# A change to a kernel

A Trainium2 kernel in Tile for eight cores. Each change is traced through the code before it is run; then its result is given, and at the end why.

## The inputs

From the reference program:

~~~python
kernel_name = 'mk_macaron_d1_jaxref_r4_3ccc56'
~~~

The reference program's inputs, by name, type and shape, before any split over the cores:

~~~text
L0_attn_x: bfloat16 [8, 512, 256]
L0_attn_wq_w: bfloat16 [256, 256]
L0_attn_wk_w: bfloat16 [256, 256]
L0_attn_wv_w: bfloat16 [256, 256]
L0_attn_q_norm_w: bfloat16 [256]
L0_attn_k_norm_w: bfloat16 [256]
L0_attn_alpha_w: bfloat16 [1, 16384]
L0_attn_theta_w: bfloat16 [1, 16384]
L0_attn_eta_w: bfloat16 [1, 16384]
L0_attn_mem_w0: bfloat16 [512, 256]
L0_attn_mem_w1: bfloat16 [256, 512]
L0_attn_mem_ln_w: bfloat16 [256]
L0_ffn_router_w: bfloat16 [256, 8]
L0_ffn_router_b: bfloat16 [8]
L0_ffn_sw1: bfloat16 [256, 512]
L0_ffn_sb1: bfloat16 [512]
L0_ffn_sw2: bfloat16 [512, 256]
L0_ffn_sb2: bfloat16 [256]
L0_ffn_rw1: bfloat16 [8, 256, 512]
L0_ffn_rb1: bfloat16 [8, 512]
L0_ffn_rw2: bfloat16 [8, 512, 256]
L0_ffn_rb2: bfloat16 [8, 256]
~~~

## The kernel

This version passes the check below. Parts that the changes do not touch are left out, as marked.

~~~python
from concourse import mybir
from concourse.masks import make_identity
BF = mybir.dt.bfloat16
F32 = mybir.dt.float32
I32 = mybir.dt.int32
ALU = mybir.AluOpType
ACT = mybir.ActivationFunctionType
AX = mybir.AxisListType.X
G8 = [list(range(8))]
AXES = ("core_a", "core_b", "hbm")
NCH = 8
MAGIC = 1585592812.0 + 30000.0
RP, RQ, RC = 3.335, 5.0016, 0.375
def input_shard_spec():
    return {
        "L0_attn_x": (AXES, None, None),
        "L0_attn_mem_w0": (AXES, None),
        "L0_attn_mem_w1": (None, AXES),
    }
def kernel(tc, ins, outs):
    nc = tc.nc
    out = outs[0]
    I = lambda n: ins["L0_" + n][:]
    V, S, P, T = nc.vector, nc.scalar, nc.gpsimd, nc.tensor
    with tc.sbuf_pool(name="const", bufs=1) as cp, tc.sbuf_pool(name="wk", bufs=1) as wk, \
            tc.sbuf_pool(name="wk2", bufs=2) as wk2, tc.sbuf_pool(name="sm", bufs=2) as sm, \
            tc.psum_pool(name="ps", bufs=1) as pp:
        UPT = ["hps", "ysum"]
        def ct(shape, dt, name):
            return cp.tile(shape, dt, name=name)
# ... lines 31 to 53 left out
        def load_w(nm):
            nc.sync.dma_start(out=wraw[nm][:], in_=I(f"attn_w{nm}_w").rearrange("(k p) h -> p k h", p=128))
        for e in range(9):
            s1 = I("ffn_rw1")[e] if e < 8 else I("ffn_sw1")
            s2 = I("ffn_rw2")[e] if e < 8 else I("ffn_sw2")
            nc.sync.dma_start(out=w1[e][:], in_=s1.rearrange("(k p) h -> p k h", p=128))
            nc.sync.dma_start(out=w2[e][:], in_=s2.rearrange("(k p) h -> p k h", p=128))
# ... lines 61 to 76 left out
        V.memset(onesD[:], 1.0 / 256)
        onesf = ct([128, 128], F32, "onesf")
        V.memset(onesf[:], 1.0)
        ones1 = ct([1, 128], BF, "ones1")
        V.memset(ones1[:], 1.0)
        hm = ct([128, 2, 128], F32, "hm")
        V.memset(hm[:], 0.0)
        V.memset(hm[0:64, 0, :], 1.0)
        V.memset(hm[64:128, 1, :], 1.0)
        mhalf = ct([128, 1], F32, "mhalf")
        V.memset(mhalf[:], -0.5)
        phalf = ct([128, 1], F32, "phalf")
        V.memset(phalf[:], 0.5)
        def rsq(dst, src, scale, eps, n):
            tmp = sm.tile([128, n], F32, name=f"rsq{n}")
            V.tensor_scalar(out=tmp[:], in0=src, scalar1=scale, scalar2=eps, op0=ALU.mult, op1=ALU.add)
            P.tensor_tensor(out=dst, in0=tmp[:], in1=mhalf[:].broadcast_to((128, n)), op=ALU.pow)
        class Cyc:
            def __init__(self, tags):
                self.tags, self.i = tags, 0
            def __call__(self, shape, dt, name):
                self.i += 1
                return pp.tile(shape, dt, name=name, tag=self.tags[self.i % len(self.tags)])
        pro_up, pro_dn = Cyc(["bu0", "bu1", "hps"]), Cyc(["ysum"])
        k0_ps, k1_ps = Cyc(["misc"]), Cyc(["yp0"])
        def tp(dst, src, k, m, q=pro_dn):
            t_ = q([128, 512], BF, "tpp")
            T.transpose(t_[0:m, 0:k], src, ident[0:k, 0:k])
            V.tensor_copy(dst, t_[0:m, 0:k])
        b1 = ct([128, 36], F32, "b1")
        wT = {nm: ct([128, 2, 256], BF, f"w{nm}T") for nm in ("q", "k", "v")}
        lnM = ct([128, 2], F32, "lnM0")
        nbc = ct([128, 2, 256], F32, "nbc")
        Wb = wk2.tile([128, 512], BF, name="Wb")
        M = wk2.tile([128, 512], F32, name="M")
        def prep_w(nm):
            for a in range(2):
                t_ = pro_dn([128, 256], BF, "tpp")
                for b in range(2):
                    T.transpose(t_[:, 128 * b:128 * b + 128], wraw[nm][:, b, 128 * a:128 * a + 128], ident[:])
                V.tensor_copy(wT[nm][:, a, :], t_[:])
        def prep_misc():
            tp(lnM[:], lnraw[:], 2, 128)
            nps = pro_dn([128, 512], F32, "nps")
            T.matmul(nps[:], lhsT=ones1[:], rhs=nraw[:].rearrange("o a d -> o (a d)"), start=True, stop=True)
            V.tensor_copy(nbc[:].rearrange("p a d -> p (a d)"), nps[:])
        def prep_mem():
            for k in range(2):
                tp(Wb[:, 64 * k:64 * k + 64], m0raw[:, 128 * k:128 * k + 128], 64, 128)
                dupw = sm.tile([128, 2, 64], BF, name="dupw")
                P.tensor_copy(dupw[:], m1raw[:, k, :].unsqueeze(1).broadcast_to((128, 2, 64)))
                tp(Wb[:, 256 + 128 * k:384 + 128 * k], dupw[:].rearrange("p a b -> p (a b)"), 128, 128)
            P.tensor_copy(Wb[:, 128:256], m1raw[:].rearrange("p a b -> p (a b)"))
            P.tensor_copy(M[:], Wb[:])
        xTs = ct([128, 4, 2, 128], BF, "xTs")
        wE = [ct([128, 9], F32, f"wE{j}") for j in range(4)]
        def ln_a(X):
            st = sm.tile([128, 6], F32, name="st")
            V.bn_stats(out=st[:], in_=X)
            mv = sm.tile([128, 2], F32, name="mv")
            V.bn_aggr(out=mv[:], in_=st[:])
            rstd = sm.tile([128, 1], F32, name="rstd")
            rsq(rstd[:], mv[:, 1:2], 1.0, 1e-5, 1)
            return mv, rstd
        def ln_b(X, mv, rstd):
            nmr = sm.tile([128, 1], F32, name="nmr")
            V.scalar_tensor_tensor(out=nmr[:], in0=mv[:, 0:1], scalar=-1.0, in1=rstd[:], op0=ALU.mult, op1=ALU.mult)
            hi = sm.tile([128, 256], BF, name="hi")
            V.tensor_scalar(out=hi[:], in0=X, scalar1=rstd[:], scalar2=nmr[:], op0=ALU.mult, op1=ALU.add)
            return nmr, hi
        def pre(j, X, acc, up, dn, tail=False, fast=False):
# ... lines 148 to 150 left out
            xf = wk.tile([128, 256], F32, name="xf")
            lo = wk.tile([128, 256], BF, name="lo")
            if fast:
                S.activation(xf[:], X, ACT.Identity, bias=nmr[:], scale=rstd[:])
                V.tensor_tensor(out=lo[:], in0=xf[:], in1=hi[:], op=ALU.subtract)
            else:
                P.tensor_scalar(out=xf[:], in0=X, scalar1=rstd[:], scalar2=nmr[:], op0=ALU.mult, op1=ALU.add)
# ... lines 158 to 167 left out
            xl = wk.tile([128, 2, 128], BF, name="xl")
# ... lines 169 to 173 left out
            for k in range(2):
                T.matmul(lgp[:], lhsT=xl[:, k, :], rhs=rw[:, k, :], start=False, stop=False)
            T.matmul(lgp[:], lhsT=ones1[:], rhs=rbr[:], start=False, stop=True)
            yield
            lg = sm.tile([128, 8], F32, name="lg")
            V.tensor_copy(lg[:], lgp[:])
            mx = sm.tile([128, 8], F32, name="mx")
            V.max(out=mx[:], in_=lg[:])
            d = sm.tile([128, 8], F32, name="d")
            V.tensor_scalar(out=d[:], in0=lg[:], scalar1=mx[:, 0:1], scalar2=None, op0=ALU.subtract)
            yield
            th = sm.tile([128, 8], F32, name="th")
            S.activation(th[:], d[:], ACT.Tanh, scale=0.5)
            yield
            den = sm.tile([128, 8], F32, name="den")
            V.tensor_scalar(out=den[:], in0=th[:], scalar1=-1.0, scalar2=1.0, op0=ALU.mult, op1=ALU.add)
            V.reciprocal(den[:], den[:])
            ex = sm.tile([128, 8], F32, name="ex")
            V.scalar_tensor_tensor(out=ex[:], in0=th[:], scalar=1.0, in1=den[:], op0=ALU.add, op1=ALU.mult)
            sme = sm.tile([128, 1], F32, name="sme")
            V.reduce_sum(out=sme[:], in_=ex[:], axis=AX)
            V.reciprocal(sme[:], sme[:])
            V.scalar_tensor_tensor(out=ex[:], in0=lg[:], scalar=mx[:, 1:2], in1=ex[:], op0=ALU.is_ge, op1=ALU.mult)
            w = wE[j]
            V.memset(w[:, 8:9], 0.5)
            V.tensor_scalar(out=w[:, 0:8], in0=ex[:], scalar1=sme[:], scalar2=0.5, op0=ALU.mult, op1=ALU.mult)
            wb = sm.tile([128, 9], BF, name="wb")
# ... lines 201 to 204 left out
            wTs = sm.tile([9, 128], BF, name="wTs")
            V.tensor_copy(wTs[:], wTp[0:9, :])
            yield
            bp = dn([128, 256], F32, "bp")
            T.matmul(bp[:], lhsT=wTs[:], rhs=b2[:], start=True, stop=True)
            V.tensor_tensor(out=acc, in0=bp[:], in1=X, op=ALU.add)
            yield
        def up_u(j, e, up, tag):
            u_ = up([128, 4, 128], F32, "up")
            for m in range(4):
                for k in range(2):
                    T.matmul(u_[:, m, :], lhsT=w1[e][:, k, 128 * m:128 * m + 128], rhs=xTs[:, j, k, :], start=(k == 0), stop=(k == 1))
            h1 = wk2.tile([128, 4, 128], BF, name="h1", tag=tag)
            for m in range(4):
                S.activation(h1[:, m, :], u_[:, m, :], ACT.Gelu, bias=b1[:, 4 * e + m:4 * e + m + 1])
            return h1
        def dn_u(e, h1, dn):
            d_ = dn([128, 256], F32, "dn")
            for m in range(4):
                T.matmul(d_[:], lhsT=h1[:, m, :], rhs=w2[e][:, m, :], start=(m == 0), stop=(m == 3))
            return d_
        def acc_u(j, e, d_, acc, fin):
            V.scalar_tensor_tensor(out=(fin if e == 8 else acc), in0=d_[:], scalar=wE[j][:, e:e + 1], in1=acc, op0=ALU.mult, op1=ALU.add)
        def experts(j, acc, fin, up, dn, tag="h1"):
            h1 = up_u(j, 0, up, tag)
            for e in range(9):
                yield "P"
                hn = up_u(j, e + 1, up, tag) if e < 8 else None
                d_ = dn_u(e, h1, dn)
                h1 = hn
                yield "D"
                acc_u(j, e, d_, acc, fin)
        def run(g):
            for _ in g:
                pass
        nrm_all = [ct([128, 8, 1], F32, f"nrm{t}") for t in range(NCH)]
        dln_all = [ct([128, 8, 2], F32, f"dln{t}") for t in range(NCH)]
        kk_all = [ct([128, 2048], BF, f"kka{t}") for t in range(NCH)]
        kT_all = [t_[:, 0:1024].rearrange("p (k R n) -> p k R n", k=2, R=8) for t_ in kk_all]
        ktm_all = [t_[:, 1024:2048].rearrange("p (b d) -> p b d", b=4) for t_ in kk_all]
        yr = [ct([128, 8, 128], BF, f"yr{t}") for t in range(2)]
        dyT_all = [ct([128, 2, 8, 64], BF, f"dyTa{t}") for t in range(2)]
# ... lines 247 to 250 left out
        fX = [kk_all[j][:].rearrange("p (R d) -> p R d", R=8) for j in range(4)]
        shared = [t_[:] for t_ in nrm_all + dln_all + kk_all + yr + dyT_all + dytm_all + sc_all + [fW0, fW1]]
        X1 = ct([128, 4, 256], F32, "X1")
        ktm = ct([128, 4, 256], BF, "ktm")
        kTo = ct([128, 8, 2, 64], BF, "kTo")
        VK = ct([128, 8, 2, 64], F32, "VK")
# ... lines 257 to 262 left out
        with tc.collective(replica_groups=G8, shared_outs=shared, sems=70) as cc:
            semi = [0]
            def bc(dst, src, acq, **kw):
                s_ = cc.sems[semi[0]]
                semi[0] += 1
                n = cc.remote_dma_broadcast_einops(dst, src, remote_sem=s_, **kw)
                cc.wait_inc(s_, n, acquire=[acq])
            def rms_a(nm, j, dn):
                ps = dn([128, 256], F32, "pj")
                for k in range(2):
                    T.matmul(ps[:], lhsT=xn2Ts[:, j, k, :], rhs=wT[nm][:, k, :], start=(k == 0), stop=(k == 1))
                th = wk.tile([128, 256], F32, name="pth")
                S.activation(th[:], ps[:], ACT.Tanh, scale=0.5)
                return ps, th
            def rms_b(ps, th):
                u = sm.tile([128, 256], F32, name="pu_")
                V.scalar_tensor_tensor(out=u[:], in0=th[:], scalar=1.0, in1=ps[:], op0=ALU.add, op1=ALU.mult)
                return u
            def rms_c(u):
                ms = sm.tile([128, 1], F32, name="ms")
                jk = wk.tile([128, 256], BF, name="junk")
                S.activation(jk[:], u[:], ACT.Square, accum_out=ms[:])
                return ms
            def rms_d(ms):
                r = sm.tile([128, 1], F32, name="pr")
                rsq(r[:], ms[:], 1.0 / 256, 4e-6, 1)
                return r
            def rms_e(widx, r, u, dst):
                V.scalar_tensor_tensor(out=dst, in0=u[:], scalar=r[:], in1=nbc[:, widx, :], op0=ALU.mult, op1=ALU.mult)
            def kv_block(j, up, dn):
                X = X1[:, j, :]
# ... lines 294 to 298 left out
                for k in range(2):
                    T.transpose(tp_[:, k, :], hi[:, 128 * k:128 * k + 128], ident[:])
                S.copy(xn2Ts[:, j], tp_[:])
                yield "D"
                dots = sm.tile([128, 3], F32, name="dots")
                for i in range(3):
                    junk = sm.tile([128, 256], BF, name="junk2")
                    V.scalar_tensor_tensor(out=junk[:], in0=hi[:], scalar=1.0, in1=aw[:, i, :], op0=ALU.mult, op1=ALU.mult, accum_out=dots[:, i:i + 1])
                yield "P"
                ps, th = rms_a("k", j, dn)
# ... lines 309 to 314 left out
                for h in range(2):
                    T.matmul(dps[:, h, :], lhsT=hm[:, h, :], rhs=dots[:], start=True, stop=True)
                ps = kps[:, 0:256].rearrange("p (a b) -> p a b", b=128)
                for k in range(2):
                    for kk in range(2):
                        T.matmul(ps[:, k, :], lhsT=wT["v"][:, kk, 128 * k:128 * k + 128], rhs=xn2Ts[:, j, kk, :], start=(kk == 0), stop=(kk == 1))
                th = wk.tile([128, 2, 128], F32, name="vth")
                S.activation(th[:], ps, ACT.Tanh, scale=0.5)
                yield "XD"
                r = rms_d(ms)
                sc = sm.tile([128, 2, 3], F32, name="sc")
                V.tensor_copy(sc[:], dps)
                scs = sm.tile([128, 2, 2], F32, name="scs")
                V.tensor_copy(scs[:], sc[:, :, 0:2])
                bc(sc_all[j][:], scs[:].rearrange("p h i -> p (h i)"), sc_all[j][:], repeat="R p f -> S p R f")
                vv = wk.tile([128, 2, 128], F32, name="vv")
# ... lines 331 to 333 left out
                for h in range(2):
                    t = 2 * j + h
                    bc(ktm_all[t], ktm[64 * h:64 * h + 64, j, :], ktm_all[t], repeat="R (a b) f -> S (R a) b f", sizes=dict(b=4))
                yield "P"
                t_ = up([128, 2, 128], BF, "tpk")
                for k in range(2):
                    T.transpose(t_[:, k, :], ktm[:, j, 128 * k:128 * k + 128], ident[:])
                S.copy(kTo[:, 2 * j:2 * j + 2].rearrange("p c k n -> p k c n"), t_[:].rearrange("p k (c n) -> p k c n", n=64))
                yield "XD"
                for h in range(2):
                    t = 2 * j + h
                    bc(kT_all[t], kTo[:, t], kT_all[t], repeat="R p k f -> S p k R f")
                for k in range(2):
                    V.scalar_tensor_tensor(out=VK[:, 2 * j:2 * j + 2, k, :], in0=vv[:, k, :].rearrange("p (c n) -> p c n", n=64), scalar=0.5, in1=kTo[:, 2 * j:2 * j + 2, k, :], op0=ALU.mult, op1=ALU.subtract)
                yield 'XD'
                be = sm.tile([128, 4], F32, name="be")
                V.reduce_sum(out=be[:], in_=sc_all[j][:].rearrange("p R c -> p c R"), axis=AX)
                yield "P"
                tht = sm.tile([128, 4], F32, name="tht")
                S.activation(tht[:], be[:], ACT.Tanh, scale=0.5 / 8)
                tht2 = sm.tile([128, 2], F32, name="tht2")
                S.activation(tht2[:], sc[:, :, 2], ACT.Tanh, scale=0.5)
                yield "XD"
                tv = tht[:].rearrange("p (h i) -> p i h", i=2)
# ... lines 358 to 361 left out
            def q_block(j, up, dn):
# ... lines 363 to 371 left out
                qb = sm.tile([128, 256], BF, name="qb")
                V.tensor_copy(qb[:], qtm[:, j, :])
                P.tensor_tensor(out=qtm[:, j, :], in0=qtm[:, j, :], in1=X1[:, j, :], op=ALU.add)
                yield "P"
                t_ = up([128, 2, 128], BF, "tpq")
                for k in range(2):
                    T.transpose(t_[:, k, :], qb[:, 128 * k:128 * k + 128], ident[:])
                S.copy(qT[:, j], t_[:])
            NK = 11
            class Thread:
                def __init__(self, gens):
                    self.gens, self.i, self.kind = gens, 0, None
                    self.win = -1
                    self.fresh()
                def fresh(self):
                    if self.i < len(self.gens):
                        self.g, self.kind, self.need = self.gens[self.i]
                    else:
                        self.g, self.kind, self.need = None, None, None
                def ready(self, cls=None):
                    if self.g is None or (self.need is not None and not done[self.need]):
                        return False
                    if "X" in self.kind and self.win == cur[0]:
                        return False
                    return cls is None or cls in self.kind
                def step(self):
                    self.win = cur[0]
                    try:
                        self.kind = next(self.g)
                        self.need = None
                    except StopIteration:
                        done[self.i_name()] = True
                        self.i += 1
                        self.fresh()
                def i_name(self):
                    return self.names[self.i]
            done = {}
            cur = [0]
            def window():
                cur[0] += 1
            def thread(items):
                for n, _, _, _ in items:
                    done.setdefault(n, False)
                th_ = Thread.__new__(Thread)
                th_.names = [n for n, _, _, _ in items]
                Thread.__init__(th_, [(g, k, need) for _, g, k, need in items])
                return th_
            def pump(th_, cls=None, n=1):
                for _ in range(n):
                    if not th_.ready(cls):
                        return
                    th_.step()
            def finish(name, *ths):
                while not done[name]:
                    window()
                    for th_ in ths:
                        if not done[name]:
                            pump(th_)
            bg_up, bg_dn, bg_k = Cyc(["bu0"]), Cyc(["bd"]), Cyc(["bu1"])
            def blk(j):
                return X1[:, j, :]
            p_ps = Cyc(["misc", "yp0"])
            tp(b1[:], b1raw[:], 36, 128)
            for j in range(4):
# ... lines 436 to 466 left out
            E = None
            Sx = lnS = None
            clip = None
            HAs = hps = None
            def b2_(a):
                return a.unsqueeze(1).broadcast_to((128, 2, 64))
            def st64(n):
                return wk.tile([128, 64], F32, name=n)
            for t in range(NCH):
                be_ = beta[:, t:t + 1]
                et_ = eta[:, t:t + 1]
                ct_ = cth[:, t:t + 1]
                last = t == NCH - 1
                kTt = kT_all[t]
                if t == 0:
                    hps = pp.tile([128, 512], F32, name="hps", tag="hps")
                    for h in range(2):
                        for k in range(2):
                            T.matmul(hps[64 * h:64 * h + 64, 0:256], lhsT=Wb[:, 64 * k:64 * k + 64], rhs=kTt[:, k, 4 * h:4 * h + 4, :].rearrange("p b n -> p (b n)"), start=(k == 0), stop=(k == 1))
                    Hc = hps[:, 0:256]
                else:
                    Hs = wk2.tile([128, 256], F32, name="Hs")
                    V.scalar_tensor_tensor(out=Hs[:], in0=hgp[:], scalar=clip[:], in1=HAs[:], op0=ALU.mult, op1=ALU.add)
                    Hc = Hs[:]
                    Wn = wk2.tile([128, 512], BF, name="Wb")
                    V.scalar_tensor_tensor(out=Wn[:, 256:512], in0=gp[:, 256:512], scalar=clip[:], in1=A[:, 256:512], op0=ALU.mult, op1=ALU.add)
                tT = wk2.tile([128, 256], F32, name="tT")
                S.activation(tT[:], Hc, ACT.Tanh, scale=0.5)
                uT = wk2.tile([128, 256], BF, name="uT")
                V.scalar_tensor_tensor(out=uT[:], in0=tT[:], scalar=1.0, in1=Hc, op0=ALU.add, op1=ALU.mult)
                W1T = Wb if t == 0 else Wn
                ysend = wk2.tile([128, 8, 2, 64], BF, name="ysend")
                yps = []
                for h in range(2):
                    yp = pp.tile([128, 2, 256], F32, name=f"yp{h}", tag=f"yp{h}")
                    yps.append(yp)
                    for k in range(2):
                        T.matmul(yp[:, k, :], lhsT=W1T[64 * h:64 * h + 64, 256 + 128 * k:384 + 128 * k], rhs=uT[64 * h:64 * h + 64, :], start=True, stop=True)
                if t > 0:
                    cG = wk2.tile([128, 512], F32, name="cG")
                    S.activation(cG[:, 0:256], gp[:, 0:256], ACT.Copy, scale=clip[:])
                for h in range(2):
                    o_ = ysend[:, 4 * h:4 * h + 4].rearrange("p b k n -> p k b n")
                    i_ = yps[h][:].rearrange("p k (b n) -> p k b n", n=64)
                    if h == 0:
                        S.mul(o_, i_, 0.5)
                        if t > 0:
                            S.activation(cG[:, 256:512], gp[:, 256:512], ACT.Copy, scale=clip[:])
                    else:
                        V.tensor_scalar(out=o_, in0=i_, scalar1=0.5, scalar2=None, op0=ALU.mult)
                bc(yr[t % 2][:], ysend[:].rearrange("p b k n -> p b (k n)"), yr[t % 2][:], rearrange="R p S f -> S p R f")
                if t > 0:
                    V.tensor_tensor(out=Wn[:, 0:256], in0=A[:, 0:256], in1=cG[:, 0:256], op=ALU.add)
                    lnN = sm.tile([128, 2], F32, name="lnN")
                    V.scalar_tensor_tensor(out=lnN[:], in0=red[:], scalar=clip[:], in1=lnA[:], op0=ALU.mult, op1=ALU.add)
                    lnSn = sm.tile([128, 2], F32, name="lnSn")
                    if E is None:
                        V.tensor_scalar(out=lnSn[:], in0=red[:], scalar1=clip[:], scalar2=None, op0=ALU.mult)
                    else:
                        V.scalar_tensor_tensor(out=lnSn[:], in0=red[:], scalar=clip[:], in1=lnE[:], op0=ALU.mult, op1=ALU.add)
                    lnS, Wb, lnM = lnSn, Wn, lnN
                hps2 = pp.tile([128, 512], F32, name="hps2", tag="hps")
                Hp = hps2[:, 0:256]
# ... lines 530 to 533 left out
                sps = pp.tile([128, 512], F32, name="sps", tag="misc")
                sps3 = pp.tile([128, 512], F32, name="sps3", tag="yp1")
                S1, S2, S3 = sps[:, 0:64], sps3[:, 64:128], sps3[:, 0:64]
                T.matmul(S1, lhsT=ones2b[:], rhs=epsr[:], start=True, stop=False)
                t2 = wk2.tile([128, 256], F32, name="t2")
                S.activation(t2[:], Hp, ACT.Tanh, scale=0.5)
                Hsb = wk2.tile([128, 256], F32, name="Hsb")
                S.copy(Hsb[:], Hp)
                cln = sm.tile([128, 2], F32, name="cln")
                V.tensor_scalar(out=cln[:], in0=lnM[:], scalar1=ct_, scalar2=None, op0=ALU.mult)
                L2 = sm.tile([128, 2], F32, name="L2")
                V.tensor_tensor(out=L2[:], in0=cln[:], in1=lnM[:], op=ALU.mult)
                ncln = sm.tile([128, 2], F32, name="ncln")
                V.tensor_scalar(out=ncln[:], in0=cln[:], scalar1=-1.0, scalar2=None, op0=ALU.mult)
                LA = wk.tile([128, 2, 64], F32, name="LA")
                L2b = wk.tile([128, 2, 128], BF, name="L2b")
                cVK = wk.tile([128, 2, 64], F32, name="cVK")
                for k in range(2):
                    V.tensor_scalar(out=LA[:, k, :], in0=VK[:, t, k, :], scalar1=cln[:, k:k + 1], scalar2=None, op0=ALU.mult)
                    S.activation(L2b[:, k, :], onesD[:], ACT.Copy, scale=L2[:, k:k + 1])
                if t > 0:
                    Mn = wk2.tile([128, 512], F32, name="M")
                    P.tensor_tensor(out=Mn[:], in0=A[:], in1=cG[:], op=ALU.add)
                    if E is None:
                        Sn = cG
                    else:
                        Sn = wk2.tile([128, 512], F32, name="Sn")
                        P.tensor_tensor(out=Sn[:], in0=E[:], in1=cG[:], op=ALU.add)
                    Sx, M = Sn, Mn
                window()
                pump(Et, 'D')
                sg = wk2.tile([128, 256], F32, name="sg")
                V.tensor_scalar(out=sg[:], in0=t2[:], scalar1=0.5, scalar2=0.5, op0=ALU.mult, op1=ALU.add)
                htm = wk2.tile([128, 4, 2, 64], BF, name="htm")
# ... lines 568 to 572 left out
                ysum = pp.tile([128, 512], F32, name="ysum", tag="ysum")
# ... lines 574 to 576 left out
                y2 = wk.tile([128, 2, 64], BF, name="y2")
                S.activation(y2[:], yv, ACT.Square)
                lay = wk.tile([128, 2, 64], BF, name="lay")
                V.tensor_tensor(out=lay[:], in0=LA[:], in1=yv, op=ALU.mult)
                T.matmul(S1, lhsT=onesD[:], rhs=y2[:, 0, :], start=False, stop=False)
                T.matmul(S1, lhsT=onesD[:], rhs=y2[:, 1, :], start=False, stop=True)
                for k in range(2):
                    T.matmul(S2, lhsT=L2b[:, k, :], rhs=y2[:, k, :], start=(k == 0), stop=(k == 1))
                for k in range(2):
                    T.matmul(S3, lhsT=onesD[:], rhs=lay[:, k, :], start=(k == 0), stop=(k == 1))
                L2y = wk.tile([128, 2, 64], F32, name="L2y")
                for k in range(2):
                    S.activation(L2y[:, k, :], yv[:, k, :], ACT.Copy, scale=L2[:, k:k + 1])
                S.activation(cVK[:], VK[:, t], ACT.Copy, scale=ct_)
                window()
                pump(Et, "P")
                pump(Kt, "P")
                z0, q1, q2, q3, r = map(st64, ("z0", "q1", "q2", "q3", "r"))
                V.tensor_scalar(out=z0[:].bitcast(I32), in0=S1.bitcast(I32), scalar1=-0.5, scalar2=MAGIC, op0=ALU.mult, op1=ALU.add)
                V.tensor_tensor(out=q1[:], in0=z0[:], in1=z0[:], op=ALU.mult)
                V.scalar_tensor_tensor(out=q2[:], in0=q1[:], scalar=-1.0 / (RC * RC), in1=S1, op0=ALU.mult, op1=ALU.mult)
                V.scalar_tensor_tensor(out=q3[:], in0=q2[:], scalar=RP, in1=q2[:], op0=ALU.add, op1=ALU.mult)
                V.scalar_tensor_tensor(out=r[:], in0=q3[:], scalar=RQ, in1=z0[:], op0=ALU.add, op1=ALU.mult)
                p_, r2, q_, r3, t_ = map(st64, ("p_", "r2", "q_", "r3", "t_"))
                u1 = wk.tile([128, 2, 64], F32, name="u1")
                u2 = wk.tile([128, 2, 64], F32, name="u2")
                V.tensor_tensor(out=p_[:], in0=r[:], in1=S2, op=ALU.mult)
                V.tensor_tensor(out=r2[:], in0=r[:], in1=r[:], op=ALU.mult)
                P.tensor_tensor(out=u2[:], in0=LA[:], in1=b2_(r[:]), op=ALU.mult)
                V.tensor_tensor(out=q_[:], in0=p_[:], in1=S3, op=ALU.subtract)
                V.tensor_tensor(out=r3[:], in0=r2[:], in1=r[:], op=ALU.mult)
                V.tensor_tensor(out=u1[:], in0=L2y[:], in1=b2_(r2[:]), op=ALU.mult)
                V.tensor_tensor(out=t_[:], in0=q_[:], in1=r3[:], op=ALU.mult)
                V.tensor_tensor(out=u1[:], in0=u2[:], in1=u1[:], op=ALU.subtract)
                v_ = wk.tile([128, 2, 64], F32, name="v_")
                V.tensor_tensor(out=v_[:], in0=b2_(t_[:]), in1=yv, op=ALU.mult)
                dyT = wk.tile([128, 2, 64], BF, name="dyT")
                V.tensor_tensor(out=dyT[:], in0=v_[:], in1=u1[:], op=ALU.add)
                dva, dma = dyT_all[t % 2], dytm_all[t % 2]
                bc(dva[:], dyT[:], dva[:], repeat="R p k f -> S p k R f")
                tpd = pp.tile([128, 512], BF, name="tpd", tag="misc")
                for k in range(2):
                    T.transpose(tpd[0:64, 128 * k:128 * k + 128], dyT[:, k, :], ident[:])
                dytm = wk.tile([64, 256], BF, name="dytm")
                S.copy(dytm[:], tpd[0:64, 0:256])
                bc(dma[:], dytm[:], dma[:], repeat="R (a b) f -> S (R a) b f", sizes=dict(b=4))
                a_ = wk2.tile([128, 4, 64], F32, name="a_")
                V.scalar_tensor_tensor(out=a_[:], in0=sgv, scalar=1.0, in1=htm[:, :, 0, :], op0=ALU.subtract, op1=ALU.mult)
                ds = wk2.tile([128, 4, 64], F32, name="ds")
                P.tensor_tensor(out=ds[:], in0=sgv, in1=a_[:], op=ALU.subtract)
                P.tensor_copy(htm[:, :, 1, :], htm[:, :, 0, :])
                window()
# ... lines 629 to 631 left out
                yh = wk.tile([128, 2, 64], F32, name="yh")
                V.tensor_tensor(out=yh[:], in0=b2_(r[:]), in1=yv, op=ALU.mult)
                dsend = sm.tile([128, 2], F32, name="dsend")
                e1 = wk.tile([128, 2, 64], F32, name="e1")
                for k in range(2):
                    V.scalar_tensor_tensor(out=e1[:, k, :], in0=yh[:, k, :], scalar=ncln[:, k:k + 1], in1=cVK[:, k, :], op0=ALU.mult, op1=ALU.add)
                for k in range(2):
                    e2 = wk.tile([128, 64], F32, name="e2")
                    V.scalar_tensor_tensor(out=e2[:], in0=e1[:, k, :], scalar=1.0, in1=yh[:, k, :], op0=ALU.mult, op1=ALU.mult, accum_out=dsend[:, k:k + 1])
                bc(dln_all[t][:], dsend[:], dln_all[t][:], repeat="R p f -> S p R f")
                if t > 0:
                    E = wk.tile([128, 512], F32, name="E")
                    S.activation(E[:], Sx[:], ACT.Copy, scale=et_)
                dhp = pp.tile([128, 2, 256], F32, name="dhp", tag="yp0")
                dh = dhp[:, 0, :].rearrange("p (b n) -> p b n", n=64)
# ... lines 647 to 650 left out
                dH = wk2.tile([128, 4, 64], BF, name="dH")
                V.tensor_tensor(out=dH[:], in0=dh, in1=ds[:], op=ALU.mult)
                gp = pp.tile([128, 512], F32, name="gp", tag="ysum")
                nsend = sm.tile([128, 1], F32, name="nsend")
                jk = wk2.tile([128, 256], BF, name="gjunk")
                for k in range(2):
                    for b in range(4):
                        T.matmul(gp[:, 128 + 64 * k:192 + 64 * k], lhsT=dma[:, b, 128 * k:128 * k + 128], rhs=htm[:, b, 0, :], start=(b == 0), stop=(b == 3))
                for k in range(2):
                    for b in range(4):
                        T.matmul(gp[:, 64 * k:64 * k + 64], lhsT=ktm_all[t][:, b, 128 * k:128 * k + 128], rhs=dH[:, b, :], start=(b == 0), stop=(b == 3))
                S.activation(jk[:], gp[:, 0:256], ACT.Square, accum_out=nsend[:])
                bc(nrm_all[t][:], nsend[:], nrm_all[t][:], repeat="R p f -> S p R f")
                red = sm.tile([128, 2], F32, name="red")
                V.reduce_sum(out=red[:], in_=dln_all[t][:].rearrange("p R c -> p c R"), axis=AX)
                dq = sm.tile([128, 1], F32, name="dq")
                dqj = sm.tile([128, 2], F32, name="dqj")
                V.scalar_tensor_tensor(out=dqj[:], in0=red[:], scalar=1.0, in1=red[:], op0=ALU.mult, op1=ALU.mult, accum_out=dq[:])
                A = wk2.tile([128, 512], F32, name="A")
                if t == 0:
                    S.activation(A[:], M[:], ACT.Copy, scale=be_)
                else:
                    V.scalar_tensor_tensor(out=A[:], in0=M[:], scalar=be_, in1=E[:], op0=ALU.mult, op1=ALU.add)
                if not last:
                    Gb = wk2.tile([128, 128], BF, name="Gb")
                    S.copy(Gb[:], gp[:, 0:128])
                tps = pp.tile([128, 32], F32, name="tps", tag="misc")
                T.matmul(tps[:, 8:9], lhsT=onesf[:], rhs=dq[:], start=True, stop=True)
                if not last:
                    if t in (3, 5):
                        finish("k%d" % (t // 2 + 1), Kt, Et)
                    kTn = kT_all[t + 1]
                    hps = pp.tile([128, 512], F32, name="hps", tag="hps")
                    def hmm(src, dst):
                        for h in range(2):
                            for k in range(2):
                                T.matmul(dst[64 * h:64 * h + 64, :], lhsT=src[:, 64 * k:64 * k + 64], rhs=kTn[:, k, 4 * h:4 * h + 4, :].rearrange("p b n -> p (b n)"), start=(k == 0), stop=(k == 1))
                if not last:
                    Ab = wk2.tile([128, 128], BF, name="Ab")
                    V.tensor_copy(Ab[:], A[:, 0:128])
                    hmm(Ab, hps[:, 0:256])
                    HAs = wk2.tile([128, 256], F32, name="HAs")
                    S.copy(HAs[:], hps[:, 0:256])
                if not last:
                    hgp = pp.tile([128, 256], F32, name="hgp", tag="yp1")
                    hmm(Gb, hgp[:])
                T.matmul(tps[:, 0:8], lhsT=onesf[:], rhs=nrm_all[t][:].rearrange("p R c -> p (R c)"), start=True, stop=True)
                for b in range(4):
                    T.matmul(gp[:, 256:512], lhsT=htm[:, b].rearrange("p a n -> p (a n)"), rhs=dma[:, b, :], start=(b == 0), stop=(b == 3))
                lnA = sm.tile([128, 2], F32, name="lnA")
                if t == 0:
                    E = lnE = None
                    V.tensor_scalar(out=lnA[:], in0=lnM[:], scalar1=be_, scalar2=None, op0=ALU.mult)
                else:
                    lnE = sm.tile([128, 2], F32, name="lnE")
# ... lines 706 to 709 left out
                pump(Et, "P")
                pump(Kt, None, 2)
                tot = sm.tile([128, 1], F32, name="tot")
                V.reduce_sum(out=tot[:], in_=tps[:, 0:9], axis=AX)
                P.tensor_tensor(out=tot[:], in0=tot[:], in1=phalf[:], op=ALU.pow)
                V.tensor_scalar(out=tot[:], in0=tot[:], scalar1=1e-6, scalar2=1.0, op0=ALU.add, op1=ALU.max)
                clip = sm.tile([128, 1], F32, name="clip")
                V.reciprocal(clip[:], tot[:])
            Wn = wk2.tile([128, 512], BF, name="Wb")
            V.scalar_tensor_tensor(out=Wn[:], in0=gp[:], scalar=clip[:], in1=A[:], op0=ALU.mult, op1=ALU.add)
            lnN = sm.tile([128, 2], F32, name="lnN")
            V.scalar_tensor_tensor(out=lnN[:], in0=red[:], scalar=clip[:], in1=lnA[:], op0=ALU.mult, op1=ALU.add)
            Wb, lnM = Wn, lnN
            bc(fW0[:], Wb[:, 0:128].rearrange("p (k n) -> p k n", k=2), fW0[:], repeat="R p k f -> S p k R f")
            bc(fW1[:], Wb[0:64, 256:512], fW1[:], repeat="R (a b) f -> S (R a) b f", sizes=dict(b=4))
# ... lines 725 to 727 left out
            t_up, t_dn = Cyc(["bu0", "bu1"]), Cyc(["bd", "yp1"])
            r_all = Cyc(["misc", "ysum", "hps", "yp0"])
            X2 = qtm
            def read(j, r_ps):
# ... lines 732 to 735 left out
                th = wk2.tile([128, 4, 128], F32, name="qth")
                S.activation(th[:], hp[:], ACT.Tanh, scale=0.5)
                yield
                uq = wk2.tile([128, 4, 128], BF, name="uq")
# ... lines 740 to 744 left out
                jk = wk.tile([128, 256], BF, name="junk")
                ms = sm.tile([128, 1], F32, name="ms")
                S.activation(jk[:], yq[:], ACT.Square, accum_out=ms[:])
                yield
                ysb = X1[:, j, :]
# ... lines 750 to 758 left out
            lnd = wk.tile([128, 2, 128], F32, name="lnd")
            lnp = pp.tile([128, 512], F32, name="lnp", tag="misc")
            for k in range(2):
                V.tensor_scalar(out=lnd[:, k, :], in0=ident[:], scalar1=lnM[:, k:k + 1], scalar2=None, op0=ALU.mult)
                T.matmul(lnp[:, 128 * k:128 * k + 128], lhsT=onesf[:], rhs=lnd[:, k, :], start=True, stop=True)
            lnb = wk.tile([128, 256], F32, name="lnb")
            V.tensor_copy(lnb[:], lnp[:, 0:256])
            run(rd[0])
            run(rd[1])
            for j in range(4):
                xo = sm.tile([128, 256], BF, name="xo")
                X, fin = blk(j), xo[:]
                h1 = up_u(j, 0, t_up, "h1")
                for e in range(9):
                    hn = up_u(j, e + 1, t_up, "h1" if e % 2 else "h1b") if e < 8 else None
                    d_ = dn_u(e, h1, t_dn)
                    V.scalar_tensor_tensor(out=(fin if e == 8 else X), in0=d_[:], scalar=wE[j][:, e:e + 1], in1=X, op0=ALU.mult, op1=ALU.add)
                    h1 = hn
                    if e == 1 and j < 2:
# ... lines 778 to 781 left out
~~~

## The check

Each version is built for the chip and then run in the instruction-level simulator with its race detector on. The run must end, and the outputs must be finite and agree with the reference within bounds. A version can fail by a data race, a semaphore race, a deadlock, NaN or inf, wrong values, a read of memory that it has not written, or a refusal by the build. The simulator fills memory that was never written with NaN and refuses most reads of bytes that still belong to an earlier tile. Tile gives a tile its slot at its first write; tiles of one tag take their slots in the order in which the code first writes them, while other ready work may be reordered; a deadlock over slots is found when the kernel is built.

## Change 1, to the kernel above

~~~diff
--- before.py
+++ after.py
@@ -22,7 +22,7 @@
     out = outs[0]
     I = lambda n: ins["L0_" + n][:]
     V, S, P, T = nc.vector, nc.scalar, nc.gpsimd, nc.tensor
-    with tc.sbuf_pool(name="const", bufs=1) as cp, tc.sbuf_pool(name="wk", bufs=1) as wk, \
+    with nc.allow_low_precision(reason="per-partition partial sums rounded once to bf16"), tc.sbuf_pool(name="const", bufs=1) as cp, tc.sbuf_pool(name="wk", bufs=1) as wk, \
             tc.sbuf_pool(name="wk2", bufs=2) as wk2, tc.sbuf_pool(name="sm", bufs=2) as sm, \
             tc.psum_pool(name="ps", bufs=1) as pp:
         UPT = ["hps", "ysum"]
@@ -77,9 +77,11 @@
         V.memset(onesD[:], 1.0 / 256)
         onesf = ct([128, 128], F32, "onesf")
         V.memset(onesf[:], 1.0)
+        onesb = ct([128, 128], BF, "onesb")
+        V.memset(onesb[:], 1.0)
         ones1 = ct([1, 128], BF, "ones1")
         V.memset(ones1[:], 1.0)
-        hm = ct([128, 2, 128], F32, "hm")
+        hm = ct([128, 2, 128], BF, "hm")
         V.memset(hm[:], 0.0)
         V.memset(hm[0:64, 0, :], 1.0)
         V.memset(hm[64:128, 1, :], 1.0)
@@ -237,7 +239,7 @@
         def run(g):
             for _ in g:
                 pass
-        nrm_all = [ct([128, 8, 1], F32, f"nrm{t}") for t in range(NCH)]
+        nrm_all = [ct([128, 8, 2], BF, f"nrm{t}") for t in range(NCH)]
         dln_all = [ct([128, 8, 2], F32, f"dln{t}") for t in range(NCH)]
         kk_all = [ct([128, 2048], BF, f"kka{t}") for t in range(NCH)]
         kT_all = [t_[:, 0:1024].rearrange("p (k R n) -> p k R n", k=2, R=8) for t_ in kk_all]
@@ -300,7 +302,7 @@
                     T.transpose(tp_[:, k, :], hi[:, 128 * k:128 * k + 128], ident[:])
                 S.copy(xn2Ts[:, j], tp_[:])
                 yield "D"
-                dots = sm.tile([128, 3], F32, name="dots")
+                dots = sm.tile([128, 3], BF, name="dots")
                 for i in range(3):
                     junk = sm.tile([128, 256], BF, name="junk2")
                     V.scalar_tensor_tensor(out=junk[:], in0=hi[:], scalar=1.0, in1=aw[:, i, :], op0=ALU.mult, op1=ALU.mult, accum_out=dots[:, i:i + 1])
@@ -486,37 +488,41 @@
                     Hc = hps[:, 0:256]
                 else:
                     Hs = wk2.tile([128, 256], F32, name="Hs")
-                    V.scalar_tensor_tensor(out=Hs[:], in0=hgp[:], scalar=clip[:], in1=HAs[:], op0=ALU.mult, op1=ALU.add)
                     Hc = Hs[:]
+                tT = wk2.tile([128, 256], F32, name="tT")
+                uT = wk2.tile([128, 256], BF, name="uT")
+                ysend = wk2.tile([128, 8, 2, 64], BF, name="ysend")
+                hv = [slice(0, 128), slice(128, 256)]
+                for c in hv:
+                    if t > 0:
+                        V.scalar_tensor_tensor(out=Hs[:, c], in0=hgp[:, c], scalar=tot[:], in1=HAs[:, c], op0=ALU.divide, op1=ALU.add)
+                    S.activation(tT[:, c], Hc[:, c], ACT.Tanh, scale=0.5)
+                if t > 0:
+                    clip = sm.tile([128, 1], F32, name="clip")
+                    V.reciprocal(clip[:], tot[:])
                     Wn = wk2.tile([128, 512], BF, name="Wb")
                     V.scalar_tensor_tensor(out=Wn[:, 256:512], in0=gp[:, 256:512], scalar=clip[:], in1=A[:, 256:512], op0=ALU.mult, op1=ALU.add)
-                tT = wk2.tile([128, 256], F32, name="tT")
-                S.activation(tT[:], Hc, ACT.Tanh, scale=0.5)
-                uT = wk2.tile([128, 256], BF, name="uT")
-                V.scalar_tensor_tensor(out=uT[:], in0=tT[:], scalar=1.0, in1=Hc, op0=ALU.add, op1=ALU.mult)
                 W1T = Wb if t == 0 else Wn
-                ysend = wk2.tile([128, 8, 2, 64], BF, name="ysend")
                 yps = []
-                for h in range(2):
-                    yp = pp.tile([128, 2, 256], F32, name=f"yp{h}", tag=f"yp{h}")
+                for ci, c in enumerate(hv):
+                    V.scalar_tensor_tensor(out=uT[:, c], in0=tT[:, c], scalar=1.0, in1=Hc[:, c], op0=ALU.add, op1=ALU.mult)
+                    yp = pp.tile([128, 2, 2, 2, 64], F32, name=f"yp{ci}", tag=f"yp{ci}")
                     yps.append(yp)
-                    for k in range(2):
-                        T.matmul(yp[:, k, :], lhsT=W1T[64 * h:64 * h + 64, 256 + 128 * k:384 + 128 * k], rhs=uT[64 * h:64 * h + 64, :], start=True, stop=True)
+                    for h in range(2):
+                        for k in range(2):
+                            T.matmul(yp[:, h, :, k, :], lhsT=W1T[64 * h:64 * h + 64, 256 + 128 * k:384 + 128 * k], rhs=uT[64 * h:64 * h + 64, c].rearrange("p (b n) -> p b n", n=64), start=True, stop=True)
                 if t > 0:
                     cG = wk2.tile([128, 512], F32, name="cG")
-                    S.activation(cG[:, 0:256], gp[:, 0:256], ACT.Copy, scale=clip[:])
-                for h in range(2):
-                    o_ = ysend[:, 4 * h:4 * h + 4].rearrange("p b k n -> p k b n")
-                    i_ = yps[h][:].rearrange("p k (b n) -> p k b n", n=64)
-                    if h == 0:
-                        S.mul(o_, i_, 0.5)
-                        if t > 0:
-                            S.activation(cG[:, 256:512], gp[:, 256:512], ACT.Copy, scale=clip[:])
-                    else:
-                        V.tensor_scalar(out=o_, in0=i_, scalar1=0.5, scalar2=None, op0=ALU.mult)
+                    S.activation(cG[:, 0:128], g0[:, 0:128], ACT.Copy, scale=clip[:])
+                ysv = ysend[:].rearrange("p (h c b) k n -> p c h (b k n)", h=2, c=2)
+                i_ = [yp[:].rearrange("p h b k n -> p h (b k n)") for yp in yps]
+                V.tensor_scalar(out=ysv[:, 0], in0=i_[0], scalar1=0.5, scalar2=None, op0=ALU.mult)
+                S.mul(ysv[:, 1], i_[1], 0.5)
+                if t > 0:
+                    S.activation(cG[:, 128:512], gp[:, 128:512], ACT.Copy, scale=clip[:])
                 bc(yr[t % 2][:], ysend[:].rearrange("p b k n -> p b (k n)"), yr[t % 2][:], rearrange="R p S f -> S p R f")
                 if t > 0:
-                    V.tensor_tensor(out=Wn[:, 0:256], in0=A[:, 0:256], in1=cG[:, 0:256], op=ALU.add)
+                    V.tensor_tensor(out=Wn[:, 0:128], in0=A[:, 0:128], in1=cG[:, 0:128], op=ALU.add)
                     lnN = sm.tile([128, 2], F32, name="lnN")
                     V.scalar_tensor_tensor(out=lnN[:], in0=red[:], scalar=clip[:], in1=lnA[:], op0=ALU.mult, op1=ALU.add)
                     lnSn = sm.tile([128, 2], F32, name="lnSn")
@@ -560,6 +566,7 @@
                         Sn = wk2.tile([128, 512], F32, name="Sn")
                         P.tensor_tensor(out=Sn[:], in0=E[:], in1=cG[:], op=ALU.add)
                     Sx, M = Sn, Mn
+                    V.tensor_tensor(out=Wn[:, 128:256], in0=A[:, 128:256], in1=cG[:, 128:256], op=ALU.add)
                 window()
                 pump(Et, 'D')
                 sg = wk2.tile([128, 256], F32, name="sg")
@@ -592,24 +599,25 @@
                 pump(Et, "P")
                 pump(Kt, "P")
                 z0, q1, q2, q3, r = map(st64, ("z0", "q1", "q2", "q3", "r"))
+                r2, sr, p2, p4, b_, t_ = map(st64, ("r2", "sr", "p2", "p4", "b_", "t_"))
+                u1 = wk.tile([128, 2, 64], F32, name="u1")
+                u2 = wk.tile([128, 2, 64], F32, name="u2")
                 V.tensor_scalar(out=z0[:].bitcast(I32), in0=S1.bitcast(I32), scalar1=-0.5, scalar2=MAGIC, op0=ALU.mult, op1=ALU.add)
+                V.reciprocal(r2[:], S1)
                 V.tensor_tensor(out=q1[:], in0=z0[:], in1=z0[:], op=ALU.mult)
                 V.scalar_tensor_tensor(out=q2[:], in0=q1[:], scalar=-1.0 / (RC * RC), in1=S1, op0=ALU.mult, op1=ALU.mult)
+                V.tensor_tensor(out=p2[:], in0=r2[:], in1=S2, op=ALU.mult)
                 V.scalar_tensor_tensor(out=q3[:], in0=q2[:], scalar=RP, in1=q2[:], op0=ALU.add, op1=ALU.mult)
+                V.tensor_tensor(out=sr[:], in0=r2[:], in1=S3, op=ALU.mult)
                 V.scalar_tensor_tensor(out=r[:], in0=q3[:], scalar=RQ, in1=z0[:], op0=ALU.add, op1=ALU.mult)
-                p_, r2, q_, r3, t_ = map(st64, ("p_", "r2", "q_", "r3", "t_"))
-                u1 = wk.tile([128, 2, 64], F32, name="u1")
-                u2 = wk.tile([128, 2, 64], F32, name="u2")
-                V.tensor_tensor(out=p_[:], in0=r[:], in1=S2, op=ALU.mult)
-                V.tensor_tensor(out=r2[:], in0=r[:], in1=r[:], op=ALU.mult)
-                P.tensor_tensor(out=u2[:], in0=LA[:], in1=b2_(r[:]), op=ALU.mult)
-                V.tensor_tensor(out=q_[:], in0=p_[:], in1=S3, op=ALU.subtract)
-                V.tensor_tensor(out=r3[:], in0=r2[:], in1=r[:], op=ALU.mult)
+                V.tensor_tensor(out=p4[:], in0=p2[:], in1=r2[:], op=ALU.mult)
+                V.tensor_tensor(out=b_[:], in0=sr[:], in1=r[:], op=ALU.mult)
                 V.tensor_tensor(out=u1[:], in0=L2y[:], in1=b2_(r2[:]), op=ALU.mult)
-                V.tensor_tensor(out=t_[:], in0=q_[:], in1=r3[:], op=ALU.mult)
-                V.tensor_tensor(out=u1[:], in0=u2[:], in1=u1[:], op=ALU.subtract)
+                V.tensor_tensor(out=t_[:], in0=p4[:], in1=b_[:], op=ALU.subtract)
+                V.tensor_tensor(out=u2[:], in0=LA[:], in1=b2_(r[:]), op=ALU.mult)
                 v_ = wk.tile([128, 2, 64], F32, name="v_")
                 V.tensor_tensor(out=v_[:], in0=b2_(t_[:]), in1=yv, op=ALU.mult)
+                V.tensor_tensor(out=u1[:], in0=u2[:], in1=u1[:], op=ALU.subtract)
                 dyT = wk.tile([128, 2, 64], BF, name="dyT")
                 V.tensor_tensor(out=dyT[:], in0=v_[:], in1=u1[:], op=ALU.add)
                 dva, dma = dyT_all[t % 2], dytm_all[t % 2]
@@ -651,19 +659,22 @@
                 dH = wk2.tile([128, 4, 64], BF, name="dH")
                 V.tensor_tensor(out=dH[:], in0=dh, in1=ds[:], op=ALU.mult)
                 gp = pp.tile([128, 512], F32, name="gp", tag="ysum")
-                nsend = sm.tile([128, 1], F32, name="nsend")
+                nsend = sm.tile([128, 2], BF, name="nsend")
+                g0 = pp.tile([128, 512], F32, name="g0", tag="misc")
+                tps = g0[:, 128:145]
                 jk = wk2.tile([128, 256], BF, name="gjunk")
                 for k in range(2):
                     for b in range(4):
                         T.matmul(gp[:, 128 + 64 * k:192 + 64 * k], lhsT=dma[:, b, 128 * k:128 * k + 128], rhs=htm[:, b, 0, :], start=(b == 0), stop=(b == 3))
+                S.activation(jk[:, 128:256], gp[:, 128:256], ACT.Square, accum_out=nsend[:, 0:1])
                 for k in range(2):
                     for b in range(4):
-                        T.matmul(gp[:, 64 * k:64 * k + 64], lhsT=ktm_all[t][:, b, 128 * k:128 * k + 128], rhs=dH[:, b, :], start=(b == 0), stop=(b == 3))
-                S.activation(jk[:], gp[:, 0:256], ACT.Square, accum_out=nsend[:])
+                        T.matmul(g0[:, 64 * k:64 * k + 64], lhsT=ktm_all[t][:, b, 128 * k:128 * k + 128], rhs=dH[:, b, :], start=(b == 0), stop=(b == 3))
+                S.activation(jk[:, 0:128], g0[:, 0:128], ACT.Square, accum_out=nsend[:, 1:2])
                 bc(nrm_all[t][:], nsend[:], nrm_all[t][:], repeat="R p f -> S p R f")
                 red = sm.tile([128, 2], F32, name="red")
                 V.reduce_sum(out=red[:], in_=dln_all[t][:].rearrange("p R c -> p c R"), axis=AX)
-                dq = sm.tile([128, 1], F32, name="dq")
+                dq = sm.tile([128, 1], BF, name="dq")
                 dqj = sm.tile([128, 2], F32, name="dqj")
                 V.scalar_tensor_tensor(out=dqj[:], in0=red[:], scalar=1.0, in1=red[:], op0=ALU.mult, op1=ALU.mult, accum_out=dq[:])
                 A = wk2.tile([128, 512], F32, name="A")
@@ -673,9 +684,8 @@
                     V.scalar_tensor_tensor(out=A[:], in0=M[:], scalar=be_, in1=E[:], op0=ALU.mult, op1=ALU.add)
                 if not last:
                     Gb = wk2.tile([128, 128], BF, name="Gb")
-                    S.copy(Gb[:], gp[:, 0:128])
-                tps = pp.tile([128, 32], F32, name="tps", tag="misc")
-                T.matmul(tps[:, 8:9], lhsT=onesf[:], rhs=dq[:], start=True, stop=True)
+                    S.copy(Gb[:], g0[:, 0:128])
+                T.matmul(tps[:, 16:17], lhsT=onesb[:], rhs=dq[:], start=True, stop=True)
                 if not last:
                     if t in (3, 5):
                         finish("k%d" % (t // 2 + 1), Kt, Et)
@@ -694,7 +704,7 @@
                 if not last:
                     hgp = pp.tile([128, 256], F32, name="hgp", tag="yp1")
                     hmm(Gb, hgp[:])
-                T.matmul(tps[:, 0:8], lhsT=onesf[:], rhs=nrm_all[t][:].rearrange("p R c -> p (R c)"), start=True, stop=True)
+                T.matmul(tps[:, 0:16], lhsT=onesb[:], rhs=nrm_all[t][:].rearrange("p R c -> p (R c)"), start=True, stop=True)
                 for b in range(4):
                     T.matmul(gp[:, 256:512], lhsT=htm[:, b].rearrange("p a n -> p (a n)"), rhs=dma[:, b, :], start=(b == 0), stop=(b == 3))
                 lnA = sm.tile([128, 2], F32, name="lnA")
@@ -710,13 +720,14 @@
                 pump(Et, "P")
                 pump(Kt, None, 2)
                 tot = sm.tile([128, 1], F32, name="tot")
-                V.reduce_sum(out=tot[:], in_=tps[:, 0:9], axis=AX)
+                V.reduce_sum(out=tot[:], in_=tps[:, 0:17], axis=AX)
                 P.tensor_tensor(out=tot[:], in0=tot[:], in1=phalf[:], op=ALU.pow)
                 V.tensor_scalar(out=tot[:], in0=tot[:], scalar1=1e-6, scalar2=1.0, op0=ALU.add, op1=ALU.max)
-                clip = sm.tile([128, 1], F32, name="clip")
-                V.reciprocal(clip[:], tot[:])
             Wn = wk2.tile([128, 512], BF, name="Wb")
-            V.scalar_tensor_tensor(out=Wn[:], in0=gp[:], scalar=clip[:], in1=A[:], op0=ALU.mult, op1=ALU.add)
+            clip = sm.tile([128, 1], F32, name="clip")
+            V.reciprocal(clip[:], tot[:])
+            V.scalar_tensor_tensor(out=Wn[:, 0:128], in0=g0[:, 0:128], scalar=clip[:], in1=A[:, 0:128], op0=ALU.mult, op1=ALU.add)
+            V.scalar_tensor_tensor(out=Wn[:, 256:512], in0=gp[:, 256:512], scalar=clip[:], in1=A[:, 256:512], op0=ALU.mult, op1=ALU.add)
             lnN = sm.tile([128, 2], F32, name="lnN")
             V.scalar_tensor_tensor(out=lnN[:], in0=red[:], scalar=clip[:], in1=lnA[:], op0=ALU.mult, op1=ALU.add)
             Wb, lnM = Wn, lnN
~~~

### Trace

1. The diff in order.
- The `with` line gains `nc.allow_low_precision`.
- `onesb` is new (BF, 256 bytes per partition); `hm`, `dots`, `dq` and `nsend` become BF.
- `nrm_all[t]` goes from `[128, 8, 1]` F32 to `[128, 8, 2]` BF.
- `Hs`, `tT` and `uT` are made in halves `hv`, `Hs` dividing by `tot`; `clip` moves to the next trip.
- `yp0`/`yp1` are now split by column half `c`, each `[128, 2, 2, 2, 64]`, with `h` inside.
- `cG` comes from `g0[:, 0:128]` and `gp[:, 128:512]`; `Wn[:, 128:256]` is written later.
- The `r` chain uses `V.reciprocal(r2[:], S1)`.
- `g0` (tag `misc`) holds the first gradient block and `tps = g0[:, 128:145]`.
- After the loop, `clip` is made and `Wn` is written in two parts.

2. Do the BF operands agree? `hm` with `dots`, and `onesb` with `dq` and with `nrm_all[t]`, are pairs of BF operands. `nsend` is `[128, 2]` and the broadcast pattern `R p f -> S p R f` gives `[128, 8, 2]`, 4 bytes per source, as before. The BF accumulator outputs are written under the new low-precision context. Columns 0:16 of `tps` come from the norms and 16:17 from `dq`; `reduce_sum` reads 0:17, so 17 of 17 are written. Whether left-out lines of `kv_block` read `dots` otherwise is not visible.

3. Does `tot` survive until its new readers? At t=0 it is written last, by `op1=ALU.max`. At t=1 it is read by both `ALU.divide` lines and `V.reciprocal(clip[:], tot[:])`; the next `tot` comes later in that trip, in the other of two `sm` slots. After t=7 the moved `clip` lines read it. `max` keeps it at or above 1, so the division is finite.

4. Does `g0` hold its `misc` slot long enough? It is first written after `dytm` has copied from `tpd`, the previous `misc` tile. It is read by `Gb`, by `tps` reductions and, at t+1, by `S.activation(cG[:, 0:128], g0[:, 0:128], ...)`. The next `misc` tile, `sps`, is first written by `T.matmul(S1, ...)`, after that read in code order. The background cycles are `bu0`, `bd` and `bu1`. After the loop `lnp` comes behind the `Wn` read. No cycle over that slot appears.

5. Do the start flags in the `g0` bank break a sum? The two four-matmul groups run k=0 then k=1, each complete before the next starts in code order; the `dq` and norm matmuls, with `start=True`, follow. They clear bits over the bank but not data, so `Gb` and `cG` still read the gradient. The group operands `ktm_all[t]` and `dH` are all available by the first matmul of a group, so nothing calls for a `dq` matmul to cut into it.

6. Are dropped columns read? `gp[:, 0:128]` is no longer written; the readers now take 128:256, 128:512 and 256:512. After the loop `Wn[:, 128:256]` stays unwritten, but `fW0` takes 0:128 and `fW1` takes 256:512. Inside the loop 128:256 is written before the `window()` that follows `Sx, M = Sn, Mn`; its readers are among left-out lines and cannot be checked.

7. Is the new algebra equal? Old: `(r*S2 - S3)*r^3`. New: `S2*r2*r2 - r2*S3*r` with `r2 = 1/S1`, which is `r^4*S2 - r^3*S3`. Each new Vector operation has at most one PSUM input. The values agree up to the approximation of `r`.

8. Do the halves land in the right place? For c=0, h=1, b=1 the block is R = 4+0+1 = 5. `ysv` splits `(h c b)` with h=2, c=2, b=2, so entry (1,0,1) is 5. The source `[h, (b k n)]` has 2 by 256 elements, as does the destination. Each `yp` tile is 2·2·2·64 = 512 fp32, one 2 KiB bank. The old `hgp` in `yp1` is fully read by both `Hs` halves before `yp1` is rewritten. Values and slots agree.

9. Which array rows feed each `yp` bank? The new lines are `for h in range(2): for k in range(2): T.matmul(yp[:, h, :, k, :], lhsT=W1T[64 * h:64 * h + 64, ...], rhs=uT[64 * h:64 * h + 64, c]...)`. For ci=0 the four matmuls are: h=0 k=0 and k=1 from partitions 0 to 63, then h=1 k=0 and k=1 from partitions 64 to 127. All four write 128 output partitions of the single bank of `yp0`; K is 64, so these are row tiles 0 and 64 of one tiling mode. Before the change `yp{h}` gave row tile 0 the bank of `yp0` and row tile 64 the bank of `yp1`.

10. Does anything keep the h=0 and h=1 matmuls apart? They write disjoint columns, share no operand bytes and sit on one queue, with no wait on another engine between h=0 k=1 and h=1 k=0: `uT[:, c]` covers all 128 partitions and `W1T` is already written. The Trainium skill's TensorE page says that matmuls on different row groups run concurrently, starting about 4 ns apart. Its PSUM page says that different row tiles may not access one bank at the same time, that software must keep them apart, and that 4 or more fp32 columns per matmul raise the collision error. Here each matmul writes 128 columns.

11. Does Tile's tracking order them? Two TensorE instructions on one bank get queue order only, which is enough except across row tiles. Queue order lets the second start while the first streams. The condition arises at t=0 for `yp0`, again for `yp1`, and on all eight trips. The suspicion stands: two unordered writes to one bank and the same quadrants.

12. Weighing. Types, slots, columns and algebra close on printed lines. The remaining fault is the row-tile sharing of the `yp` banks, present on every schedule from the first trip. It leaves the arithmetic itself right, so it should show as a PSUM bank conflict rather than wrong values, provided that the detector treats row tiles as concurrent. The forecast is a race at the `yp` matmuls of t=0.

Verdict before the run: it fails with a data race (chance of passing: 35 in 100).

### Result

The version failed with a data race.

~~~text
concourse.bass_interp.WorkerRaceCondition: Worker process crashed during simulation: 2 (exit code 1), 4 (exit code 1), 6 (exit code 1), 7 (exit code 1), 8 (exit code 1)
Worker 2 raised bass_rust.PsumBankConflict: PSUM bank conflict (core 1): PE WRITE(yp0_1266) and the earlier PE WRITE(yp0_1266) both use PSUM bank 1, partitions 0-31, and nothing orders them: the earlier instruction is PE instruction #834 and engine PE is only synchronized with PE instructions through #830. PSUM collision: two Tensor Engine matmuls from different row tiles (stationary operands at SBUF partitions 0 and 64, tiling mode 64x128) write the same PSUM bank quadrant (partitions 0-127 and 0-127) without ordering. The PE array runs different row tiles of one tiling mode concurrently; on  [cut]
Prior Instruction I-1268 :  PE Matmult out=[dt.float32@yp0_1266_set+64:[[512, 128], [128, 2], [1, 64]]] in=[dt.bfloat16@uT_1261_set:[[256, 64], [1, 128]], dt.bfloat16@Wb_209_set+384:[[512, 64], [1, 128]]] start_tensor_calc=True stop_tensor_calc=True tile_size=(64, 128) tile_position=(0, 0) ldweights=False  layer=timed_kernel
Current Instruction I-1269 :  PE Matmult out=[dt.float32@yp0_1266_set+256:[[512, 128], [128, 2], [1, 64]]] in=[dt.bfloat16@uT_1261_set+16384:[[256, 64], [1, 128]], dt.bfloat16@Wb_209_set+33024:[[512, 64], [1, 128]]] start_tensor_calc=True stop_tensor_calc=True tile_size=(64, 128) tile_position=(64, 0) ldweights=False  layer=timed_kernel
Prior Instruction Traceback:
File "kernel.py", line 513, in kernel
T.matmul(yp[:, h, :, k, :], lhsT=W1T[64 * h:64 * h + 64, 256 + 128 * k:384 + 128 * k], rhs=uT[64 * h:64 * h + 64, c].rearrange("p (b n) -> p b n", n=64), start=True, stop=True)
~~~

## Trying a fix

Steps 9 to 11 found this: I-1268 (tile_position (0, 0)) and I-1269 (tile_position (64, 0)) both write yp0_1266 in PSUM bank 1, unordered. These two row tiles need separate banks, or a real ordering between them; here the tiles are to be split by h and the column halves c kept inside them.

~~~diff
--- before.py
+++ after.py
@@ -504,17 +504,15 @@
                     V.scalar_tensor_tensor(out=Wn[:, 256:512], in0=gp[:, 256:512], scalar=clip[:], in1=A[:, 256:512], op0=ALU.mult, op1=ALU.add)
                 W1T = Wb if t == 0 else Wn
-                yps = []
+                yps = [pp.tile([128, 2, 2, 2, 64], F32, name=f"yp{h}", tag=f"yp{h}") for h in range(2)]
                 for ci, c in enumerate(hv):
                     V.scalar_tensor_tensor(out=uT[:, c], in0=tT[:, c], scalar=1.0, in1=Hc[:, c], op0=ALU.add, op1=ALU.mult)
-                    yp = pp.tile([128, 2, 2, 2, 64], F32, name=f"yp{ci}", tag=f"yp{ci}")
-                    yps.append(yp)
                     for h in range(2):
                         for k in range(2):
-                            T.matmul(yp[:, h, :, k, :], lhsT=W1T[64 * h:64 * h + 64, 256 + 128 * k:384 + 128 * k], rhs=uT[64 * h:64 * h + 64, c].rearrange("p (b n) -> p b n", n=64), start=True, stop=True)
+                            T.matmul(yps[h][:, ci, :, k, :], lhsT=W1T[64 * h:64 * h + 64, 256 + 128 * k:384 + 128 * k], rhs=uT[64 * h:64 * h + 64, c].rearrange("p (b n) -> p b n", n=64), start=True, stop=True)
                 if t > 0:
                     cG = wk2.tile([128, 512], F32, name="cG")
                     S.activation(cG[:, 0:128], g0[:, 0:128], ACT.Copy, scale=clip[:])
-                ysv = ysend[:].rearrange("p (h c b) k n -> p c h (b k n)", h=2, c=2)
-                i_ = [yp[:].rearrange("p h b k n -> p h (b k n)") for yp in yps]
+                ysv = ysend[:].rearrange("p (h b) k n -> p h (b k n)", h=2)
+                i_ = [yp[:].rearrange("p c b k n -> p (c b k n)") for yp in yps]
                 V.tensor_scalar(out=ysv[:, 0], in0=i_[0], scalar1=0.5, scalar2=None, op0=ALU.mult)
                 S.mul(ysv[:, 1], i_[1], 0.5)
~~~

Row tile 0 now writes only yp0 and row tile 64 only yp1, on every trip. Each tile holds 2·2·2·64 = 512 fp32, one bank as before, and its order (c b k n) equals four consecutive blocks of ysend. The c=1 start flags clear bits, not c=0 data. yp1 is taken earlier, but after both Hs reads of hgp in code order. The main risk is a later fault in the g0 and BF lines, which the stop at t=0 hid. Chance of passing: 82 in 100.

The patched version stopped with an error in the simulator.

~~~text
concourse.bass_interp.WorkerFailure: Worker process crashed during simulation: 2 (exit code 1), 3 (exit code 1), 5 (exit code 1), 6 (exit code 1), 7 (exit code 1)
Worker 2 raised NotImplementedError: DVE TensorScalarPtr wait:S[Activation_88]>=153 out=[dt.float32@Hs_1545_set:[[256, 128], [1, 128]]] in=[dt.float32@hgp_1497_set:[[256, 128], [1, 128]], dt.float32@tot_1541_set:[[1, 128], [1, 1]], dt.float32@HAs_1495_set:[[256, 128], [1, 128]]] op0=AluOpType.divide reverse0=False op1=AluOpType.add reverse1=False apply_transpose=False is_tensor_scalar_addr=False is_scalar_tensor_tensor=True is_tensor_tensor_scan=False negate_second_output=False  update:S[DVE_88]++1 layer=timed_kernel: divide has no VectorE implementation on trn2 (neuron-cc rejects it); use GpS [cut]
(The other workers' errors are in this exception's `raised`, and on stderr.)
~~~

### A second try, on top of the first

The bank conflict is gone: the run got past the yp matmuls of t=0, and a second fault that it hid now shows. The message names a Vector instruction writing Hs_1545 from hgp_1497, tot_1541 and HAs_1495 with op0=divide, and says that divide has no VectorE implementation on trn2; its advice on GpSimd is cut. That is the changed Hs line, first executed at t=1, since t=0 skips it. The GpSimd cannot take it either, because hgp is in PSUM. The same quotient is hgp times 1/tot. The change already forms clip as that reciprocal, only after both halves. A repair has to form clip first and multiply by it, as the kernel did before; the halves stay. No other printed line uses ALU.divide, and the later clip readers keep their operand.

~~~diff
--- before.py
+++ after.py
@@ -494,11 +494,12 @@
                 ysend = wk2.tile([128, 8, 2, 64], BF, name="ysend")
                 hv = [slice(0, 128), slice(128, 256)]
-                for c in hv:
-                    if t > 0:
-                        V.scalar_tensor_tensor(out=Hs[:, c], in0=hgp[:, c], scalar=tot[:], in1=HAs[:, c], op0=ALU.divide, op1=ALU.add)
-                    S.activation(tT[:, c], Hc[:, c], ACT.Tanh, scale=0.5)
                 if t > 0:
                     clip = sm.tile([128, 1], F32, name="clip")
                     V.reciprocal(clip[:], tot[:])
+                for c in hv:
+                    if t > 0:
+                        V.scalar_tensor_tensor(out=Hs[:, c], in0=hgp[:, c], scalar=clip[:], in1=HAs[:, c], op0=ALU.mult, op1=ALU.add)
+                    S.activation(tT[:, c], Hc[:, c], ACT.Tanh, scale=0.5)
+                if t > 0:
                     Wn = wk2.tile([128, 512], BF, name="Wb")
                     V.scalar_tensor_tensor(out=Wn[:, 256:512], in0=gp[:, 256:512], scalar=clip[:], in1=A[:, 256:512], op0=ALU.mult, op1=ALU.add)
~~~

Both Hs halves now use mult with a [128, 1] clip written just before them from tot, which the end of the previous trip made at least 1. No tile is added, and the two sm slots of clip are written once per trip as before. The simulator has already executed all of t=0, including the BF sums and g0. What remains open is the path from t=1 on: cG from g0, the later Wn[:, 128:256] and the final bounds. Chance of passing: 86 in 100.

The patched version passed the check.

The passing run confirms both cures together. The first patch was also run alone and got past the bank conflict; the second was never run without the first, and the patched version was not run on a chip. No order is added between row tiles. Evacuation by column half is given up, and `Hs` again waits for `V.reciprocal`. "All of t=0" claims too much: one worker's `Hs` at t=1 shows only what that instruction needed. "Once per trip" is false of `clip`: none at t=0, one more after the loop. No other printed place needs mending.

## Why change 1 failed

The rule that decides the first fault is on the Trainium skill's PSUM page: different row tiles may not write one bank at the same time, and software must order them. Disjoint columns do not help, since the conflict is by bank and quadrant. Before the change the tiles were made per `h`, so each row tile had its own bank and no order was needed.

The first run stopped before a second fault could show: VectorE has no divide on trn2, so `op0=ALU.divide` in the `Hs` line cannot run there. The rule comes from the second run's message. The kernel had avoided it by taking `V.reciprocal` of `tot` once and multiplying by `clip`.

A chip would be harmed by the bank sharing too: that page reports error 1004 for such pairs at 4 or more fp32 columns per matmul, and these write 128.

The trace in hindsight. The forecast was right, by the true cause. Steps 9 to 11 decided it. Step 12's condition is settled: the detector does treat row tiles as concurrent.

Step 12 called the row-tile sharing the remaining fault, but there was another. Step 3 asked whether `ALU.divide` gives a finite value and not whether VectorE has the operation, and the first failure hid this.

Step 6 left the readers of `Wn[:, 128:256]` to unseen lines, and step 2 left other readers of `dots`. The patched version leaves both as they were and passed, so neither fails this check. The halved `Hs`, `tT` and `uT` also remain there.

To carry over. When a change regroups which matmuls fill a PSUM tile, list the start partition of each stationary operand: matmuls from different row tiles of one tiling mode that write the same quadrant need separate banks, or a real ordering between them, even when their columns are disjoint. When it puts a new operation on an engine, check that the engine has it before checking the value.
